# A change to a kernel

A Trainium2 kernel in Tile for eight cores. Each change is traced through the code before it is run; then its result is given, and at the end why.

## The inputs

From the reference program:

~~~python
kernel_name = 'mk_macaron_d1_jaxref_r8_ea3c8a'
~~~

The reference program's inputs, by name, type and shape, before any split over the cores:

~~~text
L0_attn_states: bfloat16 [4, 512, 128]
L0_attn_Wq: bfloat16 [128, 1024]
L0_attn_bq: bfloat16 [1024]
L0_attn_Wk: bfloat16 [128, 1024]
L0_attn_bk: bfloat16 [1024]
L0_attn_Wv: bfloat16 [128, 1024]
L0_attn_bv: bfloat16 [1024]
L0_attn_Wo: bfloat16 [1024, 128]
L0_attn_bo: bfloat16 [128]
L0_ffn_gate_w: bfloat16 [8, 128]
L0_ffn_w1: bfloat16 [8, 128, 512]
L0_ffn_b1: bfloat16 [8, 512]
L0_ffn_w2: bfloat16 [8, 512, 128]
L0_ffn_b2: bfloat16 [8, 128]
~~~

## The kernel

This version passes the check below.

~~~python
from contextlib import ExitStack
import numpy as np
from concourse import mybir
import concourse.bass as bass
from concourse.libnrt import (
    PhysicalAddress,
    get_dma_mask_from_physical,
    logical_to_physical_core_id,
)
A = mybir.ActivationFunctionType
ALU = mybir.AluOpType
X = mybir.AxisListType.X
BF = mybir.dt.bfloat16
F32 = mybir.dt.float32
POOL = mybir.EngineType.Pool
E, DFF, CAP = 8, 512, 320
EPS = 1e-5
NEG = -30000.0
def input_shard_spec():
    return {
        "L0_attn_states": (("core_a", "core_b"), "hbm", None),
        "L0_attn_Wq": (None, "hbm"),
        "L0_attn_Wk": (None, "hbm"),
        "L0_attn_Wv": (None, "hbm"),
        "L0_attn_bq": ("hbm",),
        "L0_attn_bk": ("hbm",),
        "L0_attn_bv": ("hbm",),
        "L0_attn_Wo": ("hbm", None),
    }
def consts():
    p = np.arange(128)
    ident = np.eye(128)
    maskneg = np.where(p[None, :] > p[:, None], NEG, 0.0)
    incl = (p[:, None] <= p[None, :]).astype(np.float64)
    strict = (p[:, None] < p[None, :]).astype(np.float64)
    sel = np.zeros((128, 4, 128))
    for q in range(4):
        sel[p % 32 == q, q, :] = -1.0
    bft = np.concatenate([ident, maskneg, incl, strict, sel.reshape(128, 512)], 1)
    kdec = np.broadcast_to(8.0 - np.arange(8), (128, 8))
    lower = np.broadcast_to((np.arange(8)[None, :] < np.arange(8)[:, None]).reshape(1, 64), (128, 64))
    f32t = np.concatenate([ident, kdec, lower], 1)
    return bft.astype(np.float32), f32t.astype(np.float32)
def arms(tc):
    for arm in tc.SwitchCoreId([POOL], n=128):
        rank = arm.logical % 8
        base = arm.logical - rank
        def route(to, frm=None, arm=arm, base=base, rank=rank):
            dst = logical_to_physical_core_id(base + to, arm.node_id_4)
            src = logical_to_physical_core_id(base + (rank if frm is None else frm), arm.node_id_4)
            pa = PhysicalAddress.from_phys(dst)
            return dict(pid=pa.pnc, routing_id=pa.rid, dma_engine_mask=get_dma_mask_from_physical(src, dst))
        yield rank, route
def kernel(tc, ins, outs):
    nc = tc.nc
    out = outs[0]
    with ExitStack() as es:
        sb = es.enter_context(tc.sbuf_pool(name="sb", bufs=1))
        dbl = es.enter_context(tc.sbuf_pool(name="dbl", bufs=3))
        ps = es.enter_context(tc.psum_pool(name="ps", bufs=1))
        def work():
            return ps.tile([128, 2, 512], F32, name="work", tag="w", bufs=3)
        def small(shape, dt=F32):
            return ps.tile(shape, dt, name="small", tag="s", bufs=2)
        bft, f32t = consts()
        ml = mybir.dt.np(BF) if hasattr(mybir.dt, "np") else None
        import ml_dtypes
        cb_d = nc.inline_tensor(bft.astype(ml_dtypes.bfloat16), name="cbf")
        cf_d = nc.inline_tensor(f32t, name="cf32")
        cb = sb.tile([128, 1024], BF, name="cb")
        cf = sb.tile([128, 200], F32, name="cf")
        xin = sb.tile([128, 2, 128], BF, name="xin")
        w1 = sb.tile([128, E, DFF], BF, name="w1")
        w2 = sb.tile([128, E, 4, 128], BF, name="w2")
        wq = sb.tile([128, 512], BF, name="wq")
        wk = sb.tile([128, 512], BF, name="wk")
        wv = sb.tile([128, 512], BF, name="wv")
        wo = sb.tile([128, 4, 128], BF, name="wo")
        gw = sb.tile([8, 128], BF, name="gw")
        b1r = sb.tile([8, 512], BF, name="b1r")
        b2r = sb.tile([8, 128], BF, name="b2r")
        bqr = sb.tile([4, 2, 128], BF, name="bqr")
        bvr = sb.tile([1, 512], BF, name="bvr")
        bor = sb.tile([1, 128], BF, name="bor")
        nc.sync.dma_start(out=xin[:], in_=ins["L0_attn_states"][0].rearrange("(p t) d -> p t d", t=2))
        nc.scalar.dma_start(out=cf[:], in_=cf_d[:])
        nc.sync.dma_start(out=gw[:], in_=ins["L0_ffn_gate_w"][:, :])
        nc.scalar.dma_start(out=b1r[:], in_=ins["L0_ffn_b1"][:, :])
        nc.sync.dma_start(out=w1[:, 0:2], in_=ins["L0_ffn_w1"][0:2].rearrange("e d h -> d e h"))
        nc.scalar.dma_start(out=w2[:, 0:2], in_=ins["L0_ffn_w2"][0:2].rearrange("e (p c) d -> p e c d", c=4))
        nc.sync.dma_start(out=cb[:], in_=cb_d[:])
        nc.sync.dma_start(out=b2r[:], in_=ins["L0_ffn_b2"][:, :])
        for e in range(2, 8, 2):
            nc.sync.dma_start(out=w1[:, e:e + 2], in_=ins["L0_ffn_w1"][e:e + 2].rearrange("e d h -> d e h"))
            nc.sync.dma_start(out=w2[:, e:e + 2], in_=ins["L0_ffn_w2"][e:e + 2].rearrange("e (p c) d -> p e c d", c=4))
        nc.sync.dma_start(out=wq[:], in_=ins["L0_attn_Wq"][:, :])
        nc.sync.dma_start(out=wk[:], in_=ins["L0_attn_Wk"][:, :])
        nc.sync.dma_start(out=wv[:], in_=ins["L0_attn_Wv"][:, :])
        nc.sync.dma_start(out=wo[:], in_=ins["L0_attn_Wo"].rearrange("(j p) d -> p j d", p=128))
        nc.sync.dma_start(out=bqr[:, 0, :], in_=ins["L0_attn_bq"].rearrange("(j p) -> j p", p=128))
        nc.sync.dma_start(out=bqr[:, 1, :], in_=ins["L0_attn_bk"].rearrange("(j p) -> j p", p=128))
        nc.sync.dma_start(out=bvr[:], in_=ins["L0_attn_bv"].rearrange("(o p) -> o p", o=1))
        nc.sync.dma_start(out=bor[:], in_=ins["L0_attn_bo"].rearrange("(o p) -> o p", o=1))
        identb, maskneg, incl, strict = (cb[:, 128 * i:128 * i + 128] for i in range(4))
        sel = cb[:, 512:1024].rearrange("p (q k) -> p q k", q=4)
        identf = cf[:, 0:128]
        kdec = cf[:, 128:136]
        lower = cf[0:1, 136:200].rearrange("p (a b) -> p a b", a=8)
        onesb = sb.tile([128, 128], BF, name="onesb")
        onesf = sb.tile([1, 128], F32, name="onesf")
        half = sb.tile([1, 128], BF, name="half")
        mhalf = sb.tile([128, 2], F32, name="mhalf")
        cnt_all = [sb.tile([1, 8, 8], F32, name=f"cnt_all{i}") for i in range(2)]
        xT = sb.tile([128, 512], BF, name="xT")
        peer = sb.tile([128, 2, 128], BF, name="peer")
        fin = sb.tile([128, 8, 2, 128], BF, name="fin")
        vv = sb.tile([128, 4, 8, 65], BF, name="vv")
        mt = sb.tile([128, 4, 64], BF, name="mt")
        nc.vector.memset(onesb[:], 1.0)
        nc.vector.memset(onesf[:], 1.0)
        nc.vector.memset(half[:], 0.5)
        nc.vector.memset(mhalf[:], -0.5)
        nc.gpsimd.memset(fin[:], 0.0)
        nc.gpsimd.memset(vv[:, :, :, 64:65], 1.0)
        nc.gpsimd.memset(mt[:], 0.0)
        pidv = nc.vector.partition_id()
        par = pidv % 2
        es.enter_context(nc.allow_non_contiguous_dma(reason="layouts")) if hasattr(nc, "allow_non_contiguous_dma") else None
        cc = es.enter_context(tc.collective(
            replica_groups=[list(range(8))],
            shared_outs=[cnt_all[0][:], cnt_all[1][:], xT[:], peer[:], fin[:]],
            sems=5,
        ))
        t0 = small([128, 8], BF)
        nc.tensor.transpose(t0[:], gw[:], identb[0:8, 0:8])
        gT = sb.tile([128, 8], F32, name="gT")
        nc.vector.tensor_copy(out=gT[:], in_=t0[:])
        t1 = small([128, 4, 8], BF)
        for c in range(4):
            nc.tensor.transpose(t1[:, c, :], b1r[:].rearrange("e (p c) -> e c p", c=4)[:, c, :], identb[0:8, 0:8])
        b1T = sb.tile([128, 4, 8], F32, name="b1T")
        nc.vector.tensor_copy(out=b1T[:], in_=t1[:])
        x0 = sb.tile([128, 2, 128], F32, name="x0")
        nc.gpsimd.tensor_copy(out=x0[:], in_=xin[:])
        def layernorm(src, dt, name):
            st = sb.tile([128, 2, 6], F32, name=f"st_{name}")
            mv = sb.tile([128, 2, 2], F32, name=f"mv_{name}")
            rs = sb.tile([128, 2], F32, name=f"rs_{name}")
            xn = sb.tile([128, 2, 128], dt, name=f"xn_{name}")
            for t in range(2):
                nc.vector.bn_stats(out=st[:, t, :], in_=src[:, t, :])
            for t in range(2):
                nc.vector.bn_aggr(out=mv[:, t, :], in_=st[:, t, :])
            nc.vector.tensor_scalar(out=rs[:], in0=mv[:, :, 1], scalar1=EPS, scalar2=None, op0=ALU.add)
            nc.gpsimd.tensor_tensor(out=rs[:], in0=rs[:], in1=mhalf[:], op=ALU.pow)
            for t in range(2):
                nc.vector.tensor_scalar(out=xn[:, t, :], in0=src[:, t, :], scalar1=mv[:, t, 0:1], scalar2=rs[:, t:t + 1], op0=ALU.subtract, op1=ALU.mult)
            return xn
        def ffn(src, n):
            xn = layernorm(src, F32, f"f{n}")
            tp = small([128, 2, 128])
            for t in range(2):
                nc.tensor.transpose(tp[:, t, :], xn[:, t, :], identf)
            xTb = sb.tile([128, 2, 128], BF, name=f"xTb{n}")
            xTf = sb.tile([128, 2, 128], F32, name=f"xTf{n}")
            nc.vector.tensor_copy(out=xTb[:], in_=tp[:])
            nc.scalar.copy(out=xTf[:], in_=tp[:])
            def up(e):
                h = work()
                hv = h[:].rearrange("p a (b t) -> p (a b) t", b=2)
                for c in range(4):
                    nc.tensor.matmul(hv[:, c, :], lhsT=w1[:, e, :].rearrange("p (h c) -> p c h", c=4)[:, c, :], rhs=xTb[:].rearrange("p t d -> p (t d)"), start=True, stop=True)
                hT = dbl.tile([128, 4, 256], BF, name="hT")
                for c in range(4):
                    if c % 2 == 0 or (c == 3 and e % 4 == 3):
                        nc.scalar.activation(hT[:, c, :], hv[:, c, :], A.Relu, bias=b1T[:, c, e:e + 1])
                    else:
                        nc.vector.tensor_scalar(out=hT[:, c, :], in0=hv[:, c, :], scalar1=b1T[:, c, e:e + 1], scalar2=0.0, op0=ALU.add, op1=ALU.max)
                return hT
            hs = {0: up(0), 1: up(1)}
            lg = small([128, 2, 8])
            for t in range(2):
                nc.tensor.matmul(lg[:, t, :], lhsT=xTf[:, t, :], rhs=gT[:], start=True, stop=True)
            mx = sb.tile([128, 2], F32, name=f"mx{n}")
            ld = sb.tile([128, 2, 8], F32, name=f"ld{n}")
            ex = sb.tile([128, 2, 8], F32, name=f"ex{n}")
            sm = sb.tile([128, 2], F32, name=f"sm{n}")
            pr = sb.tile([128, 2], F32, name=f"pr{n}")
            oh = sb.tile([128, 2, 8], F32, name=f"oh{n}")
            ohb = sb.tile([128, 2, 8], BF, name=f"ohb{n}")
            ms = sb.tile([128, 8], BF, name=f"ms{n}")
            nc.vector.tensor_reduce(out=mx[:], in_=lg[:], op=ALU.max, axis=X)
            nc.vector.tensor_tensor(out=ld[:], in0=lg[:], in1=mx[:].unsqueeze(2).to_broadcast([128, 2, 8]), op=ALU.subtract)
            nc.scalar.activation(ex[:], ld[:], A.Exp)
            nc.vector.tensor_reduce(out=sm[:], in_=ex[:], op=ALU.add, axis=X)
            nc.vector.reciprocal(out=pr[:], in_=sm[:])
            for t in range(2):
                nc.vector.scalar_tensor_tensor(out=oh[:, t, :], in0=ld[:, t, :], scalar=0.0, in1=kdec, op0=ALU.is_ge, op1=ALU.mult)
            nc.vector.tensor_reduce(out=mx[:], in_=oh[:], op=ALU.max, axis=X)
            nc.vector.tensor_tensor(out=oh[:], in0=oh[:], in1=mx[:].unsqueeze(2).to_broadcast([128, 2, 8]), op=ALU.is_equal)
            nc.vector.tensor_copy(out=ohb[:], in_=oh[:])
            nc.vector.tensor_tensor(out=ms[:], in0=ohb[:, 0, :], in1=ohb[:, 1, :], op=ALU.add)
            cp = small([1, 8])
            nc.tensor.matmul(cp[:], lhsT=onesb[:, 0:1], rhs=ms[:], start=True, stop=True)
            cnt = sb.tile([1, 8], F32, name=f"cnt{n}")
            nc.vector.tensor_copy(out=cnt[:], in_=cp[:])
            inc = cc.remote_dma_broadcast_einops(cnt_all[n][:], cnt[:], remote_sem=cc.sems[n], repeat="R p f -> S p R f")
            cc.wait_inc(cc.sems[n], inc, acquire=[cnt_all[n][:]])
            tw = small([8, 2, 128], F32)
            for t in range(2):
                nc.tensor.transpose(tw[:, t, :], oh[:, t, :], identf)
            ohT = sb.tile([8, 2, 128], BF, name=f"ohT{n}")
            nc.vector.tensor_copy(out=ohT[:], in_=tw[:])
            bp = small([128, 2, 128])
            for t in range(2):
                nc.tensor.matmul(bp[:, t, :], lhsT=ohT[:, t, :], rhs=b2r[:], start=True, stop=True)
            acc = sb.tile([128, 2, 128], F32, name=f"acc{n}")
            nc.scalar.copy(out=acc[:], in_=bp[:])
            def down(e, hT):
                y = small([128, 2, 128])
                for t in range(2):
                    for c in range(4):
                        nc.tensor.matmul(y[:, t, :], lhsT=hT[:, c, t * 128:t * 128 + 128], rhs=w2[:, e, c, :], start=(c == 0), stop=(c == 3))
                for t in range(2):
                    nc.vector.scalar_tensor_tensor(out=acc[:, t, :], in0=y[:, t, :], scalar=oh[:, t, e:e + 1], in1=acc[:, t, :], op0=ALU.mult, op1=ALU.add)
            for e in range(E):
                if e + 2 < E:
                    hs[e + 2] = up(e + 2)
                down(e, hs.pop(e))
            off = sb.tile([1, 8], F32, name=f"off{n}")
            offm = sb.tile([1, 8, 8], F32, name=f"offm{n}")
            nc.vector.tensor_tensor(out=offm[:], in0=cnt_all[n][:], in1=lower[:, bass.ds(pidv, 1), :].rearrange("p o r -> p (o r)").unsqueeze(2).to_broadcast([1, 8, 8]), op=ALU.mult)
            nc.vector.tensor_reduce(out=off[:], in_=offm[:].rearrange("p r e -> p e r"), op=ALU.add, axis=X)
            rk = small([128, 2, 8])
            nc.tensor.matmul(rk[:, 0, :], lhsT=incl, rhs=ohb[:, 0, :], start=True, stop=False)
            nc.tensor.matmul(rk[:, 0, :], lhsT=strict, rhs=ohb[:, 1, :], start=False, stop=False)
            nc.tensor.matmul(rk[:, 0, :], lhsT=onesf[:], rhs=off[:], start=False, stop=True)
            nc.tensor.matmul(rk[:, 1, :], lhsT=incl, rhs=ms[:], start=True, stop=False)
            nc.tensor.matmul(rk[:, 1, :], lhsT=onesf[:], rhs=off[:], start=False, stop=True)
            rm = sb.tile([128, 2, 8], F32, name=f"rm{n}")
            rr = sb.tile([128, 2], F32, name=f"rr{n}")
            kw = sb.tile([128, 2], F32, name=f"kw{n}")
            nc.vector.tensor_tensor(out=rm[:], in0=rk[:], in1=oh[:], op=ALU.mult)
            nc.vector.tensor_reduce(out=rr[:], in_=rm[:], op=ALU.add, axis=X)
            nc.vector.tensor_scalar(out=rr[:], in0=rr[:], scalar1=CAP + 0.5, scalar2=0.5, op0=ALU.is_le, op1=ALU.mult)
            nc.vector.tensor_tensor(out=kw[:], in0=rr[:], in1=pr[:], op=ALU.mult)
            return acc, kw
        acc, kw = ffn(x0, 0)
        x1 = sb.tile([128, 2, 128], F32, name="x1")
        for t in range(2):
            nc.vector.scalar_tensor_tensor(out=x1[:, t, :], in0=acc[:, t, :], scalar=kw[:, t:t + 1], in1=x0[:, t, :], op0=ALU.mult, op1=ALU.add)
        t2 = small([128, 2, 4], BF)
        for i in range(2):
            nc.tensor.transpose(t2[:, i, :], bqr[:, i, :], identb[0:4, 0:4])
        bqT = sb.tile([128, 2, 4], F32, name="bqT")
        nc.vector.tensor_copy(out=bqT[:], in_=t2[:])
        xn1 = layernorm(x1, BF, "a")
        tpa = small([128, 2, 128], BF)
        for t in range(2):
            nc.tensor.transpose(tpa[:, t, :], xn1[:, t, :], identb)
        xTo = sb.tile([128, 256], BF, name="xTo")
        nc.vector.tensor_copy(out=xTo[:].rearrange("d (p t) -> d t p", t=2), in_=tpa[:])
        for rank, route in arms(tc):
            p = rank % 2
            r = route(rank ^ 1)
            cc.remote_dma(xT[:, p * 256:p * 256 + 256], xTo[:], remote_sem=cc.sems[2], **r)
        cc.wait_inc(cc.sems[2], 16, acquire=[xT[:]])
        nc.vector.tensor_copy(out=xT[:, bass.ds(par * 256, 256)], in_=xTo[:])
        qT = sb.tile([128, 4, 512], BF, name="qT")
        kT = sb.tile([128, 4, 512], BF, name="kT")
        for j in range(4):
            pq = work()
            nc.tensor.matmul(pq[:, 0, :], lhsT=wq[:, j * 128:j * 128 + 128], rhs=xT[:], start=True, stop=True)
            nc.tensor.matmul(pq[:, 1, :], lhsT=wk[:, j * 128:j * 128 + 128], rhs=xT[:], start=True, stop=True)
            nc.scalar.activation(qT[:, j, :], pq[:, 0, :], A.Tanh, bias=bqT[:, 0, j:j + 1])
            nc.scalar.activation(kT[:, j, :], pq[:, 1, :], A.Tanh, bias=bqT[:, 1, j:j + 1])
        for i in range(2):
            pvt = work()
            for u in range(2):
                kb = 2 * i + u
                nc.tensor.matmul(pvt[:, u, :], lhsT=xT[:, kb * 128:kb * 128 + 128], rhs=wv[:], start=True, stop=False)
                nc.tensor.matmul(pvt[:, u, :], lhsT=onesb[0:1, :], rhs=bvr[:], start=False, stop=True)
            nc.scalar.activation(vv[:, 2 * i:2 * i + 2, :, 0:64], pvt[:].rearrange("p u (h d) -> p u h d", d=64), A.Tanh)
        cT = sb.tile([128, 4, 512], BF, name="cT")
        mT = sb.tile([64, 4, 128], BF, name="mT")
        def maxima(j):
            for qb in range(4):
                s = work()
                n = (qb + 1) * 128
                for u in range(2):
                    rows = slice(64 * u, 64 * u + 64)
                    nc.tensor.matmul(s[:, u, 0:n], lhsT=qT[rows, j, qb * 128:qb * 128 + 128], rhs=kT[rows, j, 0:n], start=True, stop=False)
                for u in range(2):
                    nc.tensor.matmul(s[:, u, n - 128:n], lhsT=identb, rhs=maskneg, start=False, stop=True)
                nc.vector.tensor_reduce(out=mt[:, j, qb::32], in_=s[:, :, 0:n], op=ALU.max, axis=X)
            tm = small([64, 128], BF)
            nc.tensor.transpose(tm[:], mt[:, j, :], identb)
            nc.vector.tensor_copy(out=mT[:, j, :], in_=tm[:])
        def softmax(j):
            pt = dbl.tile([128, 4, 2, 512], BF, name="pt", bufs=2)
            for kb in range(4):
                s = work()
                n = 512 - kb * 128
                for u in range(2):
                    rows = slice(64 * u, 64 * u + 64)
                    nc.tensor.matmul(s[:, u, 0:n], lhsT=kT[rows, j, kb * 128:kb * 128 + 128], rhs=qT[rows, j, kb * 128:512], start=True, stop=False)
                for qb in range(kb, 4):
                    for u in range(2):
                        rows = slice(32 * u, 32 * u + 32)
                        nc.tensor.matmul(s[:, u, (qb - kb) * 128:(qb - kb) * 128 + 128], lhsT=sel[rows, qb, :], rhs=mT[rows, j, :], start=False, stop=(qb == 3))
                nc.scalar.activation(pt[:, kb, :, kb * 128:512], s[:, :, 0:n], A.Exp, scale=0.125)
                dg = pt[:, kb, :, kb * 128:kb * 128 + 128]
                nc.gpsimd.affine_select(out=dg, in_=dg, pattern=[[0, 2], [1, 128]], base=0, channel_multiplier=-1, compare_op=ALU.is_ge, fill=0.0)
            return pt
        def context(j, pt):
            tc_ = small([128, 4, 128], BF)
            for i in range(2):
                c = small([128, 2, 2, 65])
                for w in range(2):
                    qb = 2 * i + w
                    for u in range(2):
                        for kb in range(qb + 1):
                            nc.tensor.matmul(c[:, w, u, :], lhsT=pt[:, kb, u, qb * 128:qb * 128 + 128], rhs=vv[:, kb, 2 * j + u, :], start=(kb == 0), stop=(kb == qb))
                rc = dbl.tile([128, 2, 2], F32, name="rc")
                cn = dbl.tile([128, 2, 2, 64], BF, name="cn")
                nc.vector.reciprocal(out=rc[:], in_=c[:, :, :, 64])
                nc.vector.tensor_tensor(out=cn[:], in0=c[:, :, :, 0:64], in1=rc[:].unsqueeze(3).to_broadcast([128, 2, 2, 64]), op=ALU.mult)
                for w in range(2):
                    nc.tensor.transpose(tc_[:, 2 * i + w, :], cn[:, w].rearrange("p u d -> p (u d)"), identb)
            nc.vector.tensor_copy(out=cT[:, j, :], in_=tc_[:].rearrange("p a b -> p (a b)"))
        maxima(0)
        for j in range(4):
            if j + 1 < 4:
                maxima(j + 1)
            pt = softmax(j)
            context(j, pt)
        po = small([128, 4, 128])
        for h in range(4):
            nc.tensor.matmul(po[:, h, :], lhsT=half[:], rhs=bor[:], start=True, stop=False)
            for j in range(4):
                nc.tensor.matmul(po[:, h, :], lhsT=cT[:, j, (h // 2) * 256 + h % 2:(h // 2) * 256 + 256:2], rhs=wo[:, j, :], start=False, stop=(j == 3))
        part = sb.tile([128, 4, 128], BF, name="part")
        nc.scalar.copy(out=part[:], in_=po[:])
        for rank, route in arms(tc):
            o = 2 * (1 - rank % 2)
            cc.remote_dma(peer[:], part[:, o:o + 2, :], remote_sem=cc.sems[3], **route(rank ^ 1))
        cc.wait_inc(cc.sems[3], 16, acquire=[peer[:]])
        osum = sb.tile([128, 2, 128], F32, name="osum")
        x2 = sb.tile([128, 2, 128], F32, name="x2")
        nc.vector.tensor_tensor(out=osum[:], in0=po[:, bass.ds(par * 2, 2), :], in1=peer[:], op=ALU.add)
        nc.scalar.activation(osum[:], osum[:], A.Tanh)
        nc.vector.tensor_tensor(out=x2[:], in0=x1[:], in1=osum[:], op=ALU.add)
        acc, kw = ffn(x2, 1)
        x3 = sb.tile([128, 2, 128], BF, name="x3")
        for t in range(2):
            nc.vector.scalar_tensor_tensor(out=x3[:, t, :], in0=acc[:, t, :], scalar=kw[:, t:t + 1], in1=x2[:, t, :], op0=ALU.mult, op1=ALU.add)
        for rank, route in arms(tc):
            if rank:
                cc.remote_dma(fin[:, rank], x3[:], remote_sem=cc.sems[4], **route(0))
            else:
                n = sum(bin(route(0, frm=q)["dma_engine_mask"]).count("1") for q in range(1, 8))
                cc.wait_inc(cc.sems[4], n, acquire=[fin[:]])
        nc.vector.tensor_copy(out=fin[:, 0], in_=x3[:])
        nc.sync.dma_start(out=out.rearrange("b (h p t) d -> p (b h) t d", h=2, t=2), in_=fin[:])
~~~

## The check

Each version is built for the chip and then run in the instruction-level simulator with its race detector on. The run must end, and the outputs must be finite and agree with the reference within bounds. A version can fail by a data race, a semaphore race, a deadlock, NaN or inf, wrong values, a read of memory that it has not written, or a refusal by the build. The simulator fills memory that was never written with NaN and refuses most reads of bytes that still belong to an earlier tile. Tile gives a tile its slot at its first write; tiles of one tag take their slots in the order in which the code first writes them, while other ready work may be reordered; a deadlock over slots is found when the kernel is built.

## Change 1, to the kernel above

~~~diff
--- before.py
+++ after.py
@@ -1,5 +1,4 @@
 from contextlib import ExitStack
-import numpy as np
 from concourse import mybir
 import concourse.bass as bass
 from concourse.libnrt import (
@@ -27,20 +26,6 @@
         "L0_attn_bv": ("hbm",),
         "L0_attn_Wo": ("hbm", None),
     }
-def consts():
-    p = np.arange(128)
-    ident = np.eye(128)
-    maskneg = np.where(p[None, :] > p[:, None], NEG, 0.0)
-    incl = (p[:, None] <= p[None, :]).astype(np.float64)
-    strict = (p[:, None] < p[None, :]).astype(np.float64)
-    sel = np.zeros((128, 4, 128))
-    for q in range(4):
-        sel[p % 32 == q, q, :] = -1.0
-    bft = np.concatenate([ident, maskneg, incl, strict, sel.reshape(128, 512)], 1)
-    kdec = np.broadcast_to(8.0 - np.arange(8), (128, 8))
-    lower = np.broadcast_to((np.arange(8)[None, :] < np.arange(8)[:, None]).reshape(1, 64), (128, 64))
-    f32t = np.concatenate([ident, kdec, lower], 1)
-    return bft.astype(np.float32), f32t.astype(np.float32)
 def arms(tc):
     for arm in tc.SwitchCoreId([POOL], n=128):
         rank = arm.logical % 8
@@ -62,13 +47,7 @@
             return ps.tile([128, 2, 512], F32, name="work", tag="w", bufs=3)
         def small(shape, dt=F32):
             return ps.tile(shape, dt, name="small", tag="s", bufs=2)
-        bft, f32t = consts()
-        ml = mybir.dt.np(BF) if hasattr(mybir.dt, "np") else None
-        import ml_dtypes
-        cb_d = nc.inline_tensor(bft.astype(ml_dtypes.bfloat16), name="cbf")
-        cf_d = nc.inline_tensor(f32t, name="cf32")
-        cb = sb.tile([128, 1024], BF, name="cb")
-        cf = sb.tile([128, 200], F32, name="cf")
+        es.enter_context(tc.manual_schedule())
         xin = sb.tile([128, 2, 128], BF, name="xin")
         w1 = sb.tile([128, E, DFF], BF, name="w1")
         w2 = sb.tile([128, E, 4, 128], BF, name="w2")
@@ -83,16 +62,13 @@
         bvr = sb.tile([1, 512], BF, name="bvr")
         bor = sb.tile([1, 128], BF, name="bor")
         nc.sync.dma_start(out=xin[:], in_=ins["L0_attn_states"][0].rearrange("(p t) d -> p t d", t=2))
-        nc.scalar.dma_start(out=cf[:], in_=cf_d[:])
-        nc.sync.dma_start(out=gw[:], in_=ins["L0_ffn_gate_w"][:, :])
+        nc.scalar.dma_start(out=gw[:], in_=ins["L0_ffn_gate_w"][:, :])
         nc.scalar.dma_start(out=b1r[:], in_=ins["L0_ffn_b1"][:, :])
-        nc.sync.dma_start(out=w1[:, 0:2], in_=ins["L0_ffn_w1"][0:2].rearrange("e d h -> d e h"))
-        nc.scalar.dma_start(out=w2[:, 0:2], in_=ins["L0_ffn_w2"][0:2].rearrange("e (p c) d -> p e c d", c=4))
-        nc.sync.dma_start(out=cb[:], in_=cb_d[:])
-        nc.sync.dma_start(out=b2r[:], in_=ins["L0_ffn_b2"][:, :])
-        for e in range(2, 8, 2):
+        for e in range(0, 8, 2):
             nc.sync.dma_start(out=w1[:, e:e + 2], in_=ins["L0_ffn_w1"][e:e + 2].rearrange("e d h -> d e h"))
             nc.sync.dma_start(out=w2[:, e:e + 2], in_=ins["L0_ffn_w2"][e:e + 2].rearrange("e (p c) d -> p e c d", c=4))
+            if e == 0:
+                nc.sync.dma_start(out=b2r[:], in_=ins["L0_ffn_b2"][:, :])
         nc.sync.dma_start(out=wq[:], in_=ins["L0_attn_Wq"][:, :])
         nc.sync.dma_start(out=wk[:], in_=ins["L0_attn_Wk"][:, :])
         nc.sync.dma_start(out=wv[:], in_=ins["L0_attn_Wv"][:, :])
@@ -101,47 +77,61 @@
         nc.sync.dma_start(out=bqr[:, 1, :], in_=ins["L0_attn_bk"].rearrange("(j p) -> j p", p=128))
         nc.sync.dma_start(out=bvr[:], in_=ins["L0_attn_bv"].rearrange("(o p) -> o p", o=1))
         nc.sync.dma_start(out=bor[:], in_=ins["L0_attn_bo"].rearrange("(o p) -> o p", o=1))
-        identb, maskneg, incl, strict = (cb[:, 128 * i:128 * i + 128] for i in range(4))
-        sel = cb[:, 512:1024].rearrange("p (q k) -> p q k", q=4)
-        identf = cf[:, 0:128]
-        kdec = cf[:, 128:136]
-        lower = cf[0:1, 136:200].rearrange("p (a b) -> p a b", a=8)
+        identb = sb.tile([128, 128], BF, name="identb")
+        identf = sb.tile([128, 128], F32, name="identf")
+        maskneg = sb.tile([128, 128], BF, name="maskneg")
+        incl = sb.tile([128, 128], BF, name="incl")
+        strict = sb.tile([128, 128], BF, name="strict")
+        sel = sb.tile([128, 4, 128], BF, name="sel")
+        kdec = sb.tile([128, 8], F32, name="kdec")
+        lower = sb.tile([1, 8, 8], F32, name="lower")
         onesb = sb.tile([128, 128], BF, name="onesb")
-        onesf = sb.tile([1, 128], F32, name="onesf")
+        onesf = sb.tile([128, 128], F32, name="onesf")
         half = sb.tile([1, 128], BF, name="half")
-        mhalf = sb.tile([128, 2], F32, name="mhalf")
         cnt_all = [sb.tile([1, 8, 8], F32, name=f"cnt_all{i}") for i in range(2)]
         xT = sb.tile([128, 512], BF, name="xT")
         peer = sb.tile([128, 2, 128], BF, name="peer")
         fin = sb.tile([128, 8, 2, 128], BF, name="fin")
         vv = sb.tile([128, 4, 8, 65], BF, name="vv")
-        mt = sb.tile([128, 4, 64], BF, name="mt")
+        mt = sb.tile([128, 4, 128], BF, name="mt")
+        mhalf = sb.tile([128, 2], F32, name="mhalf")
+        warm = sb.tile([128, 512], BF, name="warm")
+        def select(out, in_, pattern, base, cm, op, fill=0.0):
+            nc.gpsimd.affine_select(out=out, in_=in_, pattern=pattern, base=base, channel_multiplier=cm, compare_op=op, fill=fill)
+        nc.vector.memset(warm[:], 0.0)
+        nc.vector.memset(onesf[:], 1.0)
         nc.vector.memset(onesb[:], 1.0)
-        nc.vector.memset(onesf[:], 1.0)
+        for k in range(8):
+            nc.vector.memset(kdec[:, k:k + 1], 8.0 - k)
         nc.vector.memset(half[:], 0.5)
         nc.vector.memset(mhalf[:], -0.5)
-        nc.gpsimd.memset(fin[:], 0.0)
-        nc.gpsimd.memset(vv[:, :, :, 64:65], 1.0)
-        nc.gpsimd.memset(mt[:], 0.0)
+        nc.vector.memset(sel[:], -1.0)
+        nc.vector.memset(maskneg[:], 0.0)
+        nc.vector.memset(mt[:], 0.0)
+        nc.vector.memset(vv[:, :, :, 64:65], 1.0)
+        nc.vector.memset(fin[:], 0.0)
+        select(identf[:], onesf[:], [[-1, 128]], 0, 1, ALU.is_equal)
+        select(identb[:], onesb[:], [[-1, 128]], 0, 1, ALU.is_equal)
+        def late_consts():
+            select(strict[:], onesb[:], [[1, 128]], 0, -1, ALU.is_gt)
+            select(incl[:], onesb[:], [[1, 128]], 0, -1, ALU.is_ge)
+            select(lower[:], onesf[0:1, 0:64].rearrange("p (a b) -> p a b", a=8), [[1, 8], [-1, 8]], 0, 0, ALU.is_gt)
+            select(maskneg[:], maskneg[:], [[-1, 128]], 0, 1, ALU.is_ge, NEG)
+            for u in range(2):
+                r = sel[64 * u:64 * u + 64]
+                select(r, r, [[1, 4], [0, 128]], 0, -1, ALU.is_equal)
         pidv = nc.vector.partition_id()
         par = pidv % 2
-        es.enter_context(nc.allow_non_contiguous_dma(reason="layouts")) if hasattr(nc, "allow_non_contiguous_dma") else None
         cc = es.enter_context(tc.collective(
             replica_groups=[list(range(8))],
             shared_outs=[cnt_all[0][:], cnt_all[1][:], xT[:], peer[:], fin[:]],
             sems=5,
         ))
-        t0 = small([128, 8], BF)
-        nc.tensor.transpose(t0[:], gw[:], identb[0:8, 0:8])
-        gT = sb.tile([128, 8], F32, name="gT")
-        nc.vector.tensor_copy(out=gT[:], in_=t0[:])
-        t1 = small([128, 4, 8], BF)
-        for c in range(4):
-            nc.tensor.transpose(t1[:, c, :], b1r[:].rearrange("e (p c) -> e c p", c=4)[:, c, :], identb[0:8, 0:8])
-        b1T = sb.tile([128, 4, 8], F32, name="b1T")
-        nc.vector.tensor_copy(out=b1T[:], in_=t1[:])
-        x0 = sb.tile([128, 2, 128], F32, name="x0")
-        nc.gpsimd.tensor_copy(out=x0[:], in_=xin[:])
+        def warmup(n, cols=512):
+            if n:
+                t = small([128, 512])
+                for _ in range(n):
+                    nc.tensor.matmul(t[:, 0:cols], lhsT=warm[:, 0:128], rhs=warm[:, 0:cols], start=True, stop=True)
         def layernorm(src, dt, name):
             st = sb.tile([128, 2, 6], F32, name=f"st_{name}")
             mv = sb.tile([128, 2, 2], F32, name=f"mv_{name}")
@@ -156,31 +146,42 @@
             for t in range(2):
                 nc.vector.tensor_scalar(out=xn[:, t, :], in0=src[:, t, :], scalar1=mv[:, t, 0:1], scalar2=rs[:, t:t + 1], op0=ALU.subtract, op1=ALU.mult)
             return xn
+        gT = sb.tile([128, 8], F32, name="gT")
+        b1T = sb.tile([128, 4, 8], F32, name="b1T")
         def ffn(src, n):
             xn = layernorm(src, F32, f"f{n}")
             tp = small([128, 2, 128])
             for t in range(2):
-                nc.tensor.transpose(tp[:, t, :], xn[:, t, :], identf)
+                nc.tensor.transpose(tp[:, t, :], xn[:, t, :], identf[:])
             xTb = sb.tile([128, 2, 128], BF, name=f"xTb{n}")
             xTf = sb.tile([128, 2, 128], F32, name=f"xTf{n}")
             nc.vector.tensor_copy(out=xTb[:], in_=tp[:])
             nc.scalar.copy(out=xTf[:], in_=tp[:])
-            def up(e):
-                h = work()
-                hv = h[:].rearrange("p a (b t) -> p (a b) t", b=2)
+            if n == 0:
+                late_consts()
+                t1 = small([128, 5, 8], BF)
                 for c in range(4):
-                    nc.tensor.matmul(hv[:, c, :], lhsT=w1[:, e, :].rearrange("p (h c) -> p c h", c=4)[:, c, :], rhs=xTb[:].rearrange("p t d -> p (t d)"), start=True, stop=True)
-                hT = dbl.tile([128, 4, 256], BF, name="hT")
-                for c in range(4):
-                    if c % 2 == 0 or (c == 3 and e % 4 == 3):
-                        nc.scalar.activation(hT[:, c, :], hv[:, c, :], A.Relu, bias=b1T[:, c, e:e + 1])
-                    else:
-                        nc.vector.tensor_scalar(out=hT[:, c, :], in0=hv[:, c, :], scalar1=b1T[:, c, e:e + 1], scalar2=0.0, op0=ALU.add, op1=ALU.max)
-                return hT
-            hs = {0: up(0), 1: up(1)}
-            lg = small([128, 2, 8])
-            for t in range(2):
-                nc.tensor.matmul(lg[:, t, :], lhsT=xTf[:, t, :], rhs=gT[:], start=True, stop=True)
+                    nc.tensor.transpose(t1[:, c, :], b1r[:].rearrange("e (p c) -> e c p", c=4)[:, c, :], identb[0:8, 0:8])
+                nc.tensor.transpose(t1[:, 4, :], gw[:], identb[0:8, 0:8])
+                nc.vector.tensor_copy(out=b1T[:], in_=t1[:, 0:4, :])
+                nc.vector.tensor_copy(out=gT[:], in_=t1[:, 4, :])
+            hts = {}
+            def up(e, eng):
+                hT = dbl.tile([128, 4, 256], BF, name="hT", bufs=4)
+                hv = work()
+                for a in range(2):
+                    for b in range(2):
+                        c = 2 * a + b
+                        nc.tensor.matmul(hv[:, a, b * 256:b * 256 + 256], lhsT=w1[:, e, :].rearrange("p (h c) -> p c h", c=4)[:, c, :], rhs=xTb[:].rearrange("p t d -> p (t d)"), start=True, stop=True)
+                for a in range(2):
+                    for b in range(2):
+                        c = 2 * a + b
+                        i = hv[:, a, b * 256:b * 256 + 256]
+                        if eng[a] == "A":
+                            nc.scalar.activation(hT[:, c, :], i, A.Relu, bias=b1T[:, c, e:e + 1])
+                        else:
+                            nc.vector.tensor_scalar(out=hT[:, c, :], in0=i, scalar1=b1T[:, c, e:e + 1], scalar2=0.0, op0=ALU.add, op1=ALU.max)
+                hts[e] = hT
             mx = sb.tile([128, 2], F32, name=f"mx{n}")
             ld = sb.tile([128, 2, 8], F32, name=f"ld{n}")
             ex = sb.tile([128, 2, 8], F32, name=f"ex{n}")
@@ -189,75 +190,108 @@
             oh = sb.tile([128, 2, 8], F32, name=f"oh{n}")
             ohb = sb.tile([128, 2, 8], BF, name=f"ohb{n}")
             ms = sb.tile([128, 8], BF, name=f"ms{n}")
-            nc.vector.tensor_reduce(out=mx[:], in_=lg[:], op=ALU.max, axis=X)
-            nc.vector.tensor_tensor(out=ld[:], in0=lg[:], in1=mx[:].unsqueeze(2).to_broadcast([128, 2, 8]), op=ALU.subtract)
-            nc.scalar.activation(ex[:], ld[:], A.Exp)
-            nc.vector.tensor_reduce(out=sm[:], in_=ex[:], op=ALU.add, axis=X)
-            nc.vector.reciprocal(out=pr[:], in_=sm[:])
-            for t in range(2):
-                nc.vector.scalar_tensor_tensor(out=oh[:, t, :], in0=ld[:, t, :], scalar=0.0, in1=kdec, op0=ALU.is_ge, op1=ALU.mult)
-            nc.vector.tensor_reduce(out=mx[:], in_=oh[:], op=ALU.max, axis=X)
-            nc.vector.tensor_tensor(out=oh[:], in0=oh[:], in1=mx[:].unsqueeze(2).to_broadcast([128, 2, 8]), op=ALU.is_equal)
-            nc.vector.tensor_copy(out=ohb[:], in_=oh[:])
-            nc.vector.tensor_tensor(out=ms[:], in0=ohb[:, 0, :], in1=ohb[:, 1, :], op=ALU.add)
-            cp = small([1, 8])
-            nc.tensor.matmul(cp[:], lhsT=onesb[:, 0:1], rhs=ms[:], start=True, stop=True)
             cnt = sb.tile([1, 8], F32, name=f"cnt{n}")
-            nc.vector.tensor_copy(out=cnt[:], in_=cp[:])
-            inc = cc.remote_dma_broadcast_einops(cnt_all[n][:], cnt[:], remote_sem=cc.sems[n], repeat="R p f -> S p R f")
-            cc.wait_inc(cc.sems[n], inc, acquire=[cnt_all[n][:]])
-            tw = small([8, 2, 128], F32)
-            for t in range(2):
-                nc.tensor.transpose(tw[:, t, :], oh[:, t, :], identf)
             ohT = sb.tile([8, 2, 128], BF, name=f"ohT{n}")
-            nc.vector.tensor_copy(out=ohT[:], in_=tw[:])
-            bp = small([128, 2, 128])
-            for t in range(2):
-                nc.tensor.matmul(bp[:, t, :], lhsT=ohT[:, t, :], rhs=b2r[:], start=True, stop=True)
             acc = sb.tile([128, 2, 128], F32, name=f"acc{n}")
-            nc.scalar.copy(out=acc[:], in_=bp[:])
-            def down(e, hT):
+            off = sb.tile([1, 8], F32, name=f"off{n}")
+            offm = sb.tile([1, 8, 8], F32, name=f"offm{n}")
+            rm = sb.tile([128, 2, 8], F32, name=f"rm{n}")
+            rr = sb.tile([128, 2], F32, name=f"rr{n}")
+            kw = sb.tile([128, 2], F32, name=f"kw{n}")
+            def gate():
+                lg = small([128, 2, 8])
+                for t in range(2):
+                    nc.tensor.matmul(lg[:, t, :], lhsT=xTf[:, t, :], rhs=gT[:], start=True, stop=True)
+                nc.vector.tensor_reduce(out=mx[:], in_=lg[:], op=ALU.max, axis=X)
+                nc.vector.tensor_tensor(out=ld[:], in0=lg[:], in1=mx[:].unsqueeze(2).to_broadcast([128, 2, 8]), op=ALU.subtract)
+                nc.vector.scalar_tensor_tensor(out=oh[:], in0=ld[:], scalar=0.0, in1=kdec[:].unsqueeze(1).to_broadcast([128, 2, 8]), op0=ALU.is_ge, op1=ALU.mult)
+                nc.vector.tensor_reduce(out=mx[:], in_=oh[:], op=ALU.max, axis=X)
+                nc.vector.tensor_tensor(out=oh[:], in0=oh[:], in1=mx[:].unsqueeze(2).to_broadcast([128, 2, 8]), op=ALU.is_equal)
+            def counts():
+                nc.vector.tensor_copy(out=ohb[:], in_=oh[:])
+                nc.vector.tensor_tensor(out=ms[:], in0=ohb[:, 0, :], in1=ohb[:, 1, :], op=ALU.add)
+                cp = small([1, 8])
+                nc.tensor.matmul(cp[:], lhsT=onesb[:, 0:1], rhs=ms[:], start=True, stop=True)
+                nc.vector.tensor_copy(out=cnt[:], in_=cp[:])
+                inc = cc.remote_dma_broadcast_einops(cnt_all[n][:], cnt[:], remote_sem=cc.sems[n], repeat="R p f -> S p R f")
+                cc.wait_inc(cc.sems[n], inc, acquire=[cnt_all[n][:]])
+            def prob():
+                nc.scalar.activation(ex[:], ld[:], A.Exp)
+                nc.vector.tensor_reduce(out=sm[:], in_=ex[:], op=ALU.add, axis=X)
+                nc.vector.reciprocal(out=pr[:], in_=sm[:])
+            def bias2():
+                tw = small([8, 2, 128], F32)
+                for t in range(2):
+                    nc.tensor.transpose(tw[:, t, :], oh[:, t, :], identf[:])
+                nc.scalar.copy(out=ohT[:], in_=tw[:])
+            def bias2_add():
+                bp = small([128, 2, 128])
+                for t in range(2):
+                    nc.tensor.matmul(bp[:, t, :], lhsT=ohT[:, t, :], rhs=b2r[:], start=True, stop=True)
+                nc.vector.tensor_tensor(out=acc[:], in0=bp[:], in1=acc[:], op=ALU.add)
+            def down(e):
+                hT = hts.pop(e)
                 y = small([128, 2, 128])
                 for t in range(2):
                     for c in range(4):
                         nc.tensor.matmul(y[:, t, :], lhsT=hT[:, c, t * 128:t * 128 + 128], rhs=w2[:, e, c, :], start=(c == 0), stop=(c == 3))
                 for t in range(2):
-                    nc.vector.scalar_tensor_tensor(out=acc[:, t, :], in0=y[:, t, :], scalar=oh[:, t, e:e + 1], in1=acc[:, t, :], op0=ALU.mult, op1=ALU.add)
-            for e in range(E):
-                if e + 2 < E:
-                    hs[e + 2] = up(e + 2)
-                down(e, hs.pop(e))
-            off = sb.tile([1, 8], F32, name=f"off{n}")
-            offm = sb.tile([1, 8, 8], F32, name=f"offm{n}")
-            nc.vector.tensor_tensor(out=offm[:], in0=cnt_all[n][:], in1=lower[:, bass.ds(pidv, 1), :].rearrange("p o r -> p (o r)").unsqueeze(2).to_broadcast([1, 8, 8]), op=ALU.mult)
-            nc.vector.tensor_reduce(out=off[:], in_=offm[:].rearrange("p r e -> p e r"), op=ALU.add, axis=X)
-            rk = small([128, 2, 8])
-            nc.tensor.matmul(rk[:, 0, :], lhsT=incl, rhs=ohb[:, 0, :], start=True, stop=False)
-            nc.tensor.matmul(rk[:, 0, :], lhsT=strict, rhs=ohb[:, 1, :], start=False, stop=False)
-            nc.tensor.matmul(rk[:, 0, :], lhsT=onesf[:], rhs=off[:], start=False, stop=True)
-            nc.tensor.matmul(rk[:, 1, :], lhsT=incl, rhs=ms[:], start=True, stop=False)
-            nc.tensor.matmul(rk[:, 1, :], lhsT=onesf[:], rhs=off[:], start=False, stop=True)
-            rm = sb.tile([128, 2, 8], F32, name=f"rm{n}")
-            rr = sb.tile([128, 2], F32, name=f"rr{n}")
-            kw = sb.tile([128, 2], F32, name=f"kw{n}")
-            nc.vector.tensor_tensor(out=rm[:], in0=rk[:], in1=oh[:], op=ALU.mult)
-            nc.vector.tensor_reduce(out=rr[:], in_=rm[:], op=ALU.add, axis=X)
-            nc.vector.tensor_scalar(out=rr[:], in0=rr[:], scalar1=CAP + 0.5, scalar2=0.5, op0=ALU.is_le, op1=ALU.mult)
-            nc.vector.tensor_tensor(out=kw[:], in0=rr[:], in1=pr[:], op=ALU.mult)
+                    if e == 0:
+                        nc.vector.tensor_scalar(out=acc[:, t, :], in0=y[:, t, :], scalar1=oh[:, t, e:e + 1], scalar2=None, op0=ALU.mult)
+                    else:
+                        nc.vector.scalar_tensor_tensor(out=acc[:, t, :], in0=y[:, t, :], scalar=oh[:, t, e:e + 1], in1=acc[:, t, :], op0=ALU.mult, op1=ALU.add)
+            def ranks():
+                nc.vector.tensor_tensor(out=offm[:], in0=cnt_all[n][:], in1=lower[:, bass.ds(pidv, 1), :].rearrange("p o r -> p (o r)").unsqueeze(2).to_broadcast([1, 8, 8]), op=ALU.mult)
+                nc.vector.tensor_reduce(out=off[:], in_=offm[:].rearrange("p r e -> p e r"), op=ALU.add, axis=X)
+            def keep():
+                rk = small([128, 2, 8])
+                nc.tensor.matmul(rk[:, 0, :], lhsT=incl[:], rhs=ohb[:, 0, :], start=True, stop=False)
+                nc.tensor.matmul(rk[:, 0, :], lhsT=strict[:], rhs=ohb[:, 1, :], start=False, stop=False)
+                nc.tensor.matmul(rk[:, 0, :], lhsT=onesf[0:1, :], rhs=off[:], start=False, stop=True)
+                nc.tensor.matmul(rk[:, 1, :], lhsT=incl[:], rhs=ms[:], start=True, stop=False)
+                nc.tensor.matmul(rk[:, 1, :], lhsT=onesf[0:1, :], rhs=off[:], start=False, stop=True)
+                nc.vector.tensor_tensor(out=rm[:], in0=rk[:], in1=oh[:], op=ALU.mult)
+                nc.vector.tensor_reduce(out=rr[:], in_=rm[:], op=ALU.add, axis=X)
+                nc.vector.tensor_scalar(out=rr[:], in0=rr[:], scalar1=CAP + 0.5, scalar2=0.5, op0=ALU.is_le, op1=ALU.mult)
+                nc.vector.tensor_tensor(out=kw[:], in0=rr[:], in1=pr[:], op=ALU.mult)
+            up(0, "AA")
+            gate()
+            up(1, "AA")
+            prob()
+            counts()
+            up(2, "DA")
+            down(0)
+            bias2()
+            up(3, "AD")
+            down(1)
+            bias2_add()
+            up(4, "DA")
+            down(2)
+            up(5, "AD")
+            down(3)
+            up(6, "DA")
+            down(4)
+            ranks()
+            up(7, "AD")
+            down(5)
+            keep()
+            down(6)
+            down(7)
             return acc, kw
-        acc, kw = ffn(x0, 0)
+        warmup(8)
+        acc, kw = ffn(xin, 0)
         x1 = sb.tile([128, 2, 128], F32, name="x1")
         for t in range(2):
-            nc.vector.scalar_tensor_tensor(out=x1[:, t, :], in0=acc[:, t, :], scalar=kw[:, t:t + 1], in1=x0[:, t, :], op0=ALU.mult, op1=ALU.add)
+            nc.vector.scalar_tensor_tensor(out=x1[:, t, :], in0=acc[:, t, :], scalar=kw[:, t:t + 1], in1=xin[:, t, :], op0=ALU.mult, op1=ALU.add)
         t2 = small([128, 2, 4], BF)
         for i in range(2):
             nc.tensor.transpose(t2[:, i, :], bqr[:, i, :], identb[0:4, 0:4])
         bqT = sb.tile([128, 2, 4], F32, name="bqT")
-        nc.vector.tensor_copy(out=bqT[:], in_=t2[:])
+        nc.scalar.copy(out=bqT[:], in_=t2[:])
         xn1 = layernorm(x1, BF, "a")
         tpa = small([128, 2, 128], BF)
         for t in range(2):
-            nc.tensor.transpose(tpa[:, t, :], xn1[:, t, :], identb)
+            nc.tensor.transpose(tpa[:, t, :], xn1[:, t, :], identb[:])
         xTo = sb.tile([128, 256], BF, name="xTo")
         nc.vector.tensor_copy(out=xTo[:].rearrange("d (p t) -> d t p", t=2), in_=tpa[:])
         for rank, route in arms(tc):
@@ -266,74 +300,104 @@
             cc.remote_dma(xT[:, p * 256:p * 256 + 256], xTo[:], remote_sem=cc.sems[2], **r)
         cc.wait_inc(cc.sems[2], 16, acquire=[xT[:]])
         nc.vector.tensor_copy(out=xT[:, bass.ds(par * 256, 256)], in_=xTo[:])
+        warmup(6)
         qT = sb.tile([128, 4, 512], BF, name="qT")
         kT = sb.tile([128, 4, 512], BF, name="kT")
-        for j in range(4):
+        cT = sb.tile([128, 4, 512], BF, name="cT")
+        mT = sb.tile([128, 4, 128], BF, name="mT")
+        def qk(j):
             pq = work()
             nc.tensor.matmul(pq[:, 0, :], lhsT=wq[:, j * 128:j * 128 + 128], rhs=xT[:], start=True, stop=True)
             nc.tensor.matmul(pq[:, 1, :], lhsT=wk[:, j * 128:j * 128 + 128], rhs=xT[:], start=True, stop=True)
             nc.scalar.activation(qT[:, j, :], pq[:, 0, :], A.Tanh, bias=bqT[:, 0, j:j + 1])
             nc.scalar.activation(kT[:, j, :], pq[:, 1, :], A.Tanh, bias=bqT[:, 1, j:j + 1])
-        for i in range(2):
+        def vproj(i):
             pvt = work()
             for u in range(2):
                 kb = 2 * i + u
                 nc.tensor.matmul(pvt[:, u, :], lhsT=xT[:, kb * 128:kb * 128 + 128], rhs=wv[:], start=True, stop=False)
                 nc.tensor.matmul(pvt[:, u, :], lhsT=onesb[0:1, :], rhs=bvr[:], start=False, stop=True)
             nc.scalar.activation(vv[:, 2 * i:2 * i + 2, :, 0:64], pvt[:].rearrange("p u (h d) -> p u h d", d=64), A.Tanh)
-        cT = sb.tile([128, 4, 512], BF, name="cT")
-        mT = sb.tile([64, 4, 128], BF, name="mT")
-        def maxima(j):
-            for qb in range(4):
-                s = work()
-                n = (qb + 1) * 128
+        def maxima(j, qb):
+            s = work()
+            n = (qb + 1) * 128
+            for u in range(2):
+                rows = slice(64 * u, 64 * u + 64)
+                nc.tensor.matmul(s[:, u, 0:n], lhsT=qT[rows, j, qb * 128:qb * 128 + 128], rhs=kT[rows, j, 0:n], start=True, stop=False)
+            for v in range(2):
+                for u in range(2):
+                    rows = slice(64 * (u ^ v), 64 * (u ^ v) + 64)
+                    nc.tensor.matmul(s[:, u, n - 128:n], lhsT=identb[rows, :], rhs=maskneg[rows, :], start=False, stop=(v == 1))
+            nc.vector.tensor_reduce(out=mt[:, j, qb::64], in_=s[:, :, 0:n], op=ALU.max, axis=X)
+        def maxT(j):
+            tm = small([128, 128], BF)
+            nc.tensor.transpose(tm[:], mt[:, j, :], identb[:])
+            nc.vector.tensor_copy(out=mT[:, j, :], in_=tm[:])
+        pts = {}
+        def softmax(j, kb):
+            if kb == 0:
+                pts[j] = dbl.tile([128, 4, 2, 512], BF, name="pt", bufs=2)
+            pt = pts[j]
+            s = work()
+            n = 512 - kb * 128
+            for u in range(2):
+                rows = slice(64 * u, 64 * u + 64)
+                nc.tensor.matmul(s[:, u, 0:n], lhsT=kT[rows, j, kb * 128:kb * 128 + 128], rhs=qT[rows, j, kb * 128:512], start=True, stop=False)
+            for qb in range(kb, 4):
                 for u in range(2):
                     rows = slice(64 * u, 64 * u + 64)
-                    nc.tensor.matmul(s[:, u, 0:n], lhsT=qT[rows, j, qb * 128:qb * 128 + 128], rhs=kT[rows, j, 0:n], start=True, stop=False)
+                    nc.tensor.matmul(s[:, u, (qb - kb) * 128:(qb - kb) * 128 + 128], lhsT=sel[rows, qb, :], rhs=mT[rows, j, :], start=False, stop=(qb == 3))
+            nc.scalar.activation(pt[:, kb, :, kb * 128:512], s[:, :, 0:n], A.Exp, scale=0.125)
+            dg = pt[:, kb, :, kb * 128:kb * 128 + 128]
+            select(dg, dg, [[0, 2], [1, 128]], 0, -1, ALU.is_ge)
+        cns = {}
+        def context(j, i):
+            pt = pts[j]
+            c = small([128, 2, 2, 65])
+            for w in range(2):
+                qb = 2 * i + w
                 for u in range(2):
-                    nc.tensor.matmul(s[:, u, n - 128:n], lhsT=identb, rhs=maskneg, start=False, stop=True)
-                nc.vector.tensor_reduce(out=mt[:, j, qb::32], in_=s[:, :, 0:n], op=ALU.max, axis=X)
-            tm = small([64, 128], BF)
-            nc.tensor.transpose(tm[:], mt[:, j, :], identb)
-            nc.vector.tensor_copy(out=mT[:, j, :], in_=tm[:])
-        def softmax(j):
-            pt = dbl.tile([128, 4, 2, 512], BF, name="pt", bufs=2)
-            for kb in range(4):
-                s = work()
-                n = 512 - kb * 128
-                for u in range(2):
-                    rows = slice(64 * u, 64 * u + 64)
-                    nc.tensor.matmul(s[:, u, 0:n], lhsT=kT[rows, j, kb * 128:kb * 128 + 128], rhs=qT[rows, j, kb * 128:512], start=True, stop=False)
-                for qb in range(kb, 4):
-                    for u in range(2):
-                        rows = slice(32 * u, 32 * u + 32)
-                        nc.tensor.matmul(s[:, u, (qb - kb) * 128:(qb - kb) * 128 + 128], lhsT=sel[rows, qb, :], rhs=mT[rows, j, :], start=False, stop=(qb == 3))
-                nc.scalar.activation(pt[:, kb, :, kb * 128:512], s[:, :, 0:n], A.Exp, scale=0.125)
-                dg = pt[:, kb, :, kb * 128:kb * 128 + 128]
-                nc.gpsimd.affine_select(out=dg, in_=dg, pattern=[[0, 2], [1, 128]], base=0, channel_multiplier=-1, compare_op=ALU.is_ge, fill=0.0)
-            return pt
-        def context(j, pt):
-            tc_ = small([128, 4, 128], BF)
-            for i in range(2):
-                c = small([128, 2, 2, 65])
-                for w in range(2):
-                    qb = 2 * i + w
-                    for u in range(2):
-                        for kb in range(qb + 1):
-                            nc.tensor.matmul(c[:, w, u, :], lhsT=pt[:, kb, u, qb * 128:qb * 128 + 128], rhs=vv[:, kb, 2 * j + u, :], start=(kb == 0), stop=(kb == qb))
-                rc = dbl.tile([128, 2, 2], F32, name="rc")
-                cn = dbl.tile([128, 2, 2, 64], BF, name="cn")
-                nc.vector.reciprocal(out=rc[:], in_=c[:, :, :, 64])
-                nc.vector.tensor_tensor(out=cn[:], in0=c[:, :, :, 0:64], in1=rc[:].unsqueeze(3).to_broadcast([128, 2, 2, 64]), op=ALU.mult)
-                for w in range(2):
-                    nc.tensor.transpose(tc_[:, 2 * i + w, :], cn[:, w].rearrange("p u d -> p (u d)"), identb)
-            nc.vector.tensor_copy(out=cT[:, j, :], in_=tc_[:].rearrange("p a b -> p (a b)"))
-        maxima(0)
-        for j in range(4):
+                    for kb in range(qb + 1):
+                        nc.tensor.matmul(c[:, w, u, :], lhsT=pt[:, kb, u, qb * 128:qb * 128 + 128], rhs=vv[:, kb, 2 * j + u, :], start=(kb == 0), stop=(kb == qb))
+            rc = dbl.tile([128, 2, 2], F32, name="rc")
+            cn = dbl.tile([128, 2, 2, 64], BF, name="cn")
+            nc.vector.reciprocal(out=rc[:], in_=c[:, :, :, 64])
+            nc.vector.tensor_tensor(out=cn[:], in0=c[:, :, :, 0:64], in1=rc[:].unsqueeze(3).to_broadcast([128, 2, 2, 64]), op=ALU.mult)
+            cns[j, i] = cn
+        def contextT(j, i):
+            cn = cns.pop((j, i))
+            tt = small([128, 2, 128], BF)
+            for w in range(2):
+                nc.tensor.transpose(tt[:, w, :], cn[:, w].rearrange("p u d -> p (u d)"), identb[:])
+            nc.scalar.copy(out=cT[:, j, 256 * i:256 * i + 256], in_=tt[:].rearrange("p a b -> p (a b)"))
+        qk(0)
+        qk(1)
+        maxima(0, 0)
+        maxima(0, 1)
+        vproj(0)
+        maxima(0, 2)
+        vproj(1)
+        maxima(0, 3)
+        qk(2)
+        maxT(0)
+        for j in range(5):
+            for i in range(4):
+                if j + 1 < 4:
+                    maxima(j + 1, i)
+                if j < 4:
+                    softmax(j, i)
+                if i == 1 and j > 0:
+                    context(j - 1, 0)
+                    if j > 1:
+                        contextT(j - 2, 1)
+                if i == 3 and j > 0:
+                    context(j - 1, 1)
+                    contextT(j - 1, 0)
+            if j == 0:
+                qk(3)
             if j + 1 < 4:
-                maxima(j + 1)
-            pt = softmax(j)
-            context(j, pt)
+                maxT(j + 1)
+        contextT(3, 1)
         po = small([128, 4, 128])
         for h in range(4):
             nc.tensor.matmul(po[:, h, :], lhsT=half[:], rhs=bor[:], start=True, stop=False)
@@ -350,6 +414,7 @@
         nc.vector.tensor_tensor(out=osum[:], in0=po[:, bass.ds(par * 2, 2), :], in1=peer[:], op=ALU.add)
         nc.scalar.activation(osum[:], osum[:], A.Tanh)
         nc.vector.tensor_tensor(out=x2[:], in0=x1[:], in1=osum[:], op=ALU.add)
+        warmup(6)
         acc, kw = ffn(x2, 1)
         x3 = sb.tile([128, 2, 128], BF, name="x3")
         for t in range(2):
~~~

### Trace

1. The hunks, in order.
- numpy, `consts()`, `cb`/`cf`, their two DMAs and `allow_non_contiguous_dma` go.
- `tc.manual_schedule()` is entered before the first tile.
- `gw` moves to the scalar queue; the weight loop becomes `range(0, 8, 2)`, with `b2r` inside it.
- Constants become own tiles built by memset and `affine_select`; `onesf` grows to [128,128], `mt` to [128,4,128]; `warm` is new; three memsets move from gpsimd to vector; `late_consts` is deferred.
- `x0` goes and `xin` stands in; gate and b1 transposes share `t1` [128,5,8] inside `ffn(…, 0)`.
- `ffn` is split into functions with an explicit order; `hT` has bufs=4; `acc` is started by `down(0)`.
- `warmup` matmuls use tag "s".
- Attention is split and pipelined; `maxima` splits the mask matmul into row halves; `mT` is [128,4,128]; `sel` rows become 64u.
- The tail changes only by `warmup(6)`.

2. Names. Does anything still use a removed name? `np` was used only in `consts()`. `x0` appears nowhere later. `identf`, `identb`, `incl`, `strict` are now tiles and are used with `[:]` or an index. `lower[:, bass.ds(pidv, 1), :]` indexes a [1,8,8] tile. All resolve.

3. Non-contiguous DMA. The loads were traced before the old `enter_context`, so that context never covered them. The one plain DMA after it is the store `b (h p t) d -> p (b h) t d`, whose last dim stays contiguous; `w1` and `w2` also end in contiguous runs. Nothing printed needs the permission.

4. Constants, with numbers.
- ident: p − col == 0 keeps 1.
- `strict`: col − p > 0, matching old `p < col`. `incl`: col − p ≥ 0.
- `lower`: a − b > 0, so lower[a][b] is 1 for b < a, as before.
- `maskneg`: p − col ≥ 0 keeps 0, otherwise −30000, as before.
- `kdec` columns run 8 down to 1.
- `sel`, per half: q − p == 0 keeps −1, with p counted in the 64-row slice. Should the channel be counted absolutely instead, half u=1 becomes all 0 and no maximum is subtracted there. Scores are sums of 64 tanh products, at most 64, and 0.125·64 = 8, so exp stays finite and the normalisation cancels the shift. Values hold under either reading.
Sources `onesb`, `onesf`, `maskneg`, `sel` are fully memset first, and the in-place selects follow their memsets. `late_consts` is traced before `counts`, `ranks`, `keep` and all attention. No unwritten read.

5. `t1`: four [128,8] bf16 slices from `b1r`, slice 4 from `gw`, each 16 bytes, even runs on 4-byte starts, so the paired-word rule for bf16 transposes in the Trainium skill's PSUM page is met. `b1T` reads 0:4 and `gT` reads 4, before `up(0)` and `gate()`. Closed.

6. `xin` for `x0`: bf16 read by `bn_stats`, `tensor_scalar` and as in1 of the residual. VectorE converts to fp32, and `x0` was a plain copy, so values match.

7. `acc`. Is there a read before a write? `down(0)` writes both t with `tensor_scalar`; `down(1)` adds; `bias2_add` adds `bp` (one PSUM input, one SBUF); then e=2..7. `bias2` comes after `gate`, so `oh` is final. The sum has the same terms. `kw` needs `pr` from `prob()` and `off` from `ranks()`, both before `keep()`.

8. Slots, as code order would claim them. Tag "s", two banks: warm, tp, t1, lg, cp, y0, tw, y1, bp, y2, y3, y4, y5, rk, y6, y7; each is fully read before the next is written. Tag "w", 3×2 banks: every `work()` tile is drained in its own function. Total 6+2 = 8 banks. `hT`: up 0,1,2, down 0, up 3, down 1 … up 7, down 5: three live, four slots.
`pt`: softmax(2,0) falls in outer trip 2; context(0,1) ended trip 1 at i=3, so two slots suffice. `cn`: trip 1 makes (0,0),(0,1), retires (0,0); trip 2 makes (1,0), retires (0,1), makes (1,1), retires (1,0). At most two are live of three. Trip 4 does context(3,0), T(2,1), context(3,1), T(3,0); T(3,1) follows. Every cT block is written once. `po` is read by `osum` before `warmup(6)`. No cycle over slots.

9. Attention order. maxima(1) in trip 0 needs qk(1); maxima(2) in trip 1 needs qk(2); maxima(3) in trip 2 needs qk(3), which is emitted at the end of trip 0. maxT(j+1) closes trip j before softmax(j+1). vproj(0) and (1) come before any context. All producers precede.

10. Max indices. `mt[:, j, qb::64]` names qb and qb+64, matching the [128,2] result of the reduce. The transpose puts them in mT rows qb and 64+qb; `sel[64u:64u+64, qb]` has −1 at local row qb. The product is −max for the right head on every key row. Unused `mt` columns are 0 from the memset, so 0·0 adds nothing.

11. Mask halves: do two row tiles collide in one bank? Order: QK rows 0 → bank 0, QK rows 64 → bank 1; v=0: rows 0 → bank 0, rows 64 → bank 1; v=1: `rows = slice(64 * (u ^ v), ...)` gives rows 64 → bank 0, then rows 0 → bank 1. The Trainium skill's PSUM page says different row tiles must not access one bank at once and that software must keep them apart. The v=1 rows-64 matmul shares its row group with the v=0 rows-64 matmul, so it streams behind that one; the v=0 write to bank 0 was issued earlier, with the same 128 columns. The TensorE page says matmuls start and end in program order. The v=1 rows-0 matmul starts no earlier than v=1 rows 64, by which time bank 1's v=0 stream has passed. That spacing comes from order and equal length, not from a semaphore, so a small doubt remains. Value: identb halves times maskneg halves sum to maskneg, onto bits already set by QK.

12. Softmax now keeps rows 64u to bank u throughout, so no row tile changes within a bank there.

13. Collective. `fin`'s memset is on vector, still traced before `tc.collective`. Each core sends `cnt` before its `wait_inc`; `ranks()` blocks VectorE only after `counts()`, and no peer's `cnt` send in the same `ffn` depends on it. Semaphores 0–4 each keep one use, with the same increments. No cycle among cores.

14. `up`: bank a is read by one engine only, `eng[a]`; both 256-column groups finish before the reads. `warm` is memset before its matmuls and its result is never read.

15. Weighing. No certain fault was found. The riskiest new access is the crossed row-half mask matmul into bank u, closed by the `u ^ v` order and in-order matmuls. The behaviour of `manual_schedule` is not printed, but code order has no cycle. The forecast is a pass, with a bank conflict as the leading alternative.

Verdict before the run: it passes the check (chance of passing: 83 in 100).

### Result

The version failed with a data race.

~~~text
concourse.bass_interp.WorkerRaceCondition: Worker process crashed during simulation: 1 (exit code 1), 2 (exit code 1), 3 (exit code 1), 4 (exit code 1), 5 (exit code 1), 6 (exit code 1), 7 (exit code 1), 8 (exit code 1)
Worker 1 raised bass_rust.PsumBankConflict: PSUM bank conflict (core 0): PE WRITE(work_628) and the earlier PE WRITE(work_628) both use PSUM bank 6, partitions 0-31, and nothing orders them: the earlier instruction is PE instruction #272 and engine PE is only synchronized with PE instructions through #262. PSUM collision: two Tensor Engine matmuls from different row tiles (stationary operands at SBUF partitions 0 and 64, tiling mode 64x128) write the same PSUM bank quadrant (partitions 0-127 and 0-127) without ordering. The PE array runs different row tiles of one tiling mode concurrently; on  [cut]
Prior Instruction I-631 :  PE Matmult out=[dt.float32@work_628_set:[[1024, 128], [1, 128]]] in=[dt.bfloat16@maskneg_140_set:[[128, 64], [1, 128]], dt.bfloat16@identb_138_set:[[128, 64], [1, 128]]] start_tensor_calc=False stop_tensor_calc=False tile_size=(64, 128) tile_position=(0, 0) ldweights=False  layer=timed_kernel
Current Instruction I-633 :  PE Matmult out=[dt.float32@work_628_set:[[1024, 128], [1, 128]]] in=[dt.bfloat16@maskneg_140_set+8192:[[128, 64], [1, 128]], dt.bfloat16@identb_138_set+8192:[[128, 64], [1, 128]]] start_tensor_calc=False stop_tensor_calc=True tile_size=(64, 128) tile_position=(64, 0) ldweights=False  layer=timed_kernel
Prior Instruction Traceback:
File "kernel.py", line 375, in kernel
maxima(0, 0)
File "kernel.py", line 330, in maxima
nc.tensor.matmul(s[:, u, n - 128:n], lhsT=identb[rows, :], rhs=maskneg[rows, :], start=False, stop=(v == 1))
~~~

## Trying a fix

The message names two PE writes to bank 6. I-631 (PE instruction #272) is the mask matmul of `maxima(0, 0)` at v=0, u=0, with operands at partition 0. I-633, at tile_position (64, 0), is v=1, u=0, because `64 * (u ^ v)` gives 64. Both write `s[:, 0, 0:128]`. The message is cut after "on". Only I-632 for the other bank lies between them, and PE is synchronized through #262 only. Tile gives queue order alone, and different row tiles run concurrently, so step 11's spacing orders nothing. The line that splits the mask by `rows` set this off. The repair needs one mask matmul per bank over all 128 rows: each half holds only half of the query rows, so neither row tile alone suffices. `softmax` keeps rows 64u in bank u and needs no repair.

~~~diff
--- before.py
+++ after.py
@@ -325,8 +325,6 @@
                 rows = slice(64 * u, 64 * u + 64)
                 nc.tensor.matmul(s[:, u, 0:n], lhsT=qT[rows, j, qb * 128:qb * 128 + 128], rhs=kT[rows, j, 0:n], start=True, stop=False)
-            for v in range(2):
-                for u in range(2):
-                    rows = slice(64 * (u ^ v), 64 * (u ^ v) + 64)
-                    nc.tensor.matmul(s[:, u, n - 128:n], lhsT=identb[rows, :], rhs=maskneg[rows, :], start=False, stop=(v == 1))
+            for u in range(2):
+                nc.tensor.matmul(s[:, u, n - 128:n], lhsT=identb[:], rhs=maskneg[:], start=False, stop=True)
             nc.vector.tensor_reduce(out=mt[:, j, qb::64], in_=s[:, :, 0:n], op=ALU.max, axis=X)
         def maxT(j):
~~~

Each bank u now takes one 64-row score matmul and one 128-row mask matmul, the sequence the passing kernel used, so no second 64-row tile enters it. The sum is still scores plus `maskneg`, and the slots do not change. The remaining risk is a fault after `maxima(0, 0)` that this one hid, in the pipelined attention, the deferred `sel` selects or the second `ffn` under `manual_schedule`. The trace found none there, so a pass is likely. Chance of passing: 86 in 100.

The patched version passed the check.

The run confirms the repair and shows no later fault; the patched version was not run on a chip. It cures the fault and gives up only the row-half split of the mask. "The repair needs one mask matmul per bank" is too strong: a synchronization between the v=0 and v=1 matmuls would also order them.

## Why change 1 failed

Different row tiles may not access one PSUM bank at the same time, and software must order them; the Trainium skill's PSUM page states the rule, and queue order on TensorE does not meet it. Before the change the mask matmul used all 128 rows, so each bank received only one 64-row tile.

A run on a chip could fail too: that page measures such pairs, with error 1004 at four or more fp32 columns per matmul. Here there are 128 columns. Whether this particular spacing collides on a chip is not run.

The trace in hindsight. Step 11 found the right lines and quoted the rule, then dismissed it. From "matmuls start and end in program order" and the equal 128 columns it inferred that bank 0's rows-0 stream had passed when the rows-64 one began, and it made the mirrored inference for bank 1. Matmuls on different row groups can overlap while still starting and finishing in sequence, so that order does not keep two streams apart. The printed loop has no synchronization between the v=0 and v=1 matmuls.

Step 15 ranked this place first among the risks but still closed it by order. Step 12 holds: `softmax` keeps one 64-row tile per bank, and the patched version passed with those lines unchanged.

To carry over. When a change splits a matmul's contraction over row tiles, list for each PSUM bank and 32-partition quadrant the start partitions and the tiling mode of the matmuls that write it; two different row tiles of one tiling mode that write one bank quadrant need a synchronization between them, and TensorE program order is not a synchronization.
